# Zero fill of the score stacks by DMA, per-slot completion semaphores, and a re-timed dequantisation schedule across the attention-to-FFN boundary

A Trainium2 kernel in raw Bass, reviewed for correctness before it was run.

## The reference

~~~python
import numpy as np
import jax
import jax.numpy as jnp
def _softmax(x, axis=-1):
    return jax.nn.softmax(x, axis=axis)
def _gelu(x):
    return jax.nn.gelu(x, approximate=True)
def _silu(x):
    return jax.nn.silu(x)
def _sigmoid(x):
    return jax.nn.sigmoid(x)
def _layernorm(x, axis=-1, eps=1e-05):
    m = jnp.mean(x, axis=axis, keepdims=True)
    v = jnp.var(x, axis=axis, keepdims=True)
    return (x - m) / jnp.sqrt(v + eps)
def _scatter_add(tgt, idx, src, axis=0):
    return tgt.at[idx].add(src)
def _segment_sum(src, seg, n):
    return jax.ops.segment_sum(src, seg, n)
kernel_name = 'mk_seq_postln_d1_jaxref_r8_f42381'
def setup_inputs(seed: int=0):
    np.random.seed(seed)
    _w = jnp.asarray
    def _L0_attn_setup():
        import jax, jax.numpy as jnp
        import numpy as np
        HIDDEN = 512
        NUM_HEADS = 32
        HEAD_DIM = HIDDEN // NUM_HEADS
        def _fp8_roundtrip(x):
            return x.astype(jnp.float8_e4m3fn).astype(jnp.float32)
        key = jax.random.key(seed)
        ks = jax.random.split(key, 10)
        B, S = (2, 512)
        hidden_states = jax.random.normal(ks[0], (B, S, HIDDEN), dtype=jnp.float32)
        scale = 0.02
        def lin(kw, kb):
            w = jax.random.normal(kw, (HIDDEN, HIDDEN), dtype=jnp.float32) * scale
            b = jax.random.normal(kb, (HIDDEN,), dtype=jnp.float32) * scale
            return (w, b)
        wq, bq = lin(ks[1], ks[2])
        wk, bk = lin(ks[3], ks[4])
        wv, bv = lin(ks[5], ks[6])
        wl, bl = lin(ks[7], ks[8])
        wq, bq = (_fp8_roundtrip(wq), _fp8_roundtrip(bq))
        wk, bk = (_fp8_roundtrip(wk), _fp8_roundtrip(bk))
        wv, bv = (_fp8_roundtrip(wv), _fp8_roundtrip(bv))
        return {'hidden_states': hidden_states, 'wq': wq, 'bq': bq, 'wk': wk, 'bk': bk, 'wv': wv, 'bv': bv, 'wl': wl, 'bl': bl}
    _L0_attn_in = _L0_attn_setup()
    def _L0_ffn_setup():
        import jax, jax.numpy as jnp
        import numpy as np
        NF4_CODE = jnp.array([-1.0, -0.6961928009986877, -0.5250730514526367, -0.39491748809814453, -0.28444138169288635, -0.18477343022823334, -0.09105003625154495, 0.0, 0.07958029955625534, 0.16093020141124725, 0.24611230194568634, 0.33791524171829224, 0.44070982933044434, 0.5626170039176941, 0.7229568362236023, 1.0], dtype=jnp.float32)
        BLOCKSIZE = 64
        def nf4_quant_dequant(w):
            shape = w.shape
            flat = w.reshape(-1, BLOCKSIZE)
            absmax = jnp.max(jnp.abs(flat), axis=1, keepdims=True)
            normalized = flat / jnp.where(absmax == 0, 1.0, absmax)
            bounds = (NF4_CODE[:-1] + NF4_CODE[1:]) * 0.5
            idx = jnp.searchsorted(bounds, normalized)
            return (NF4_CODE[idx] * absmax).reshape(shape)
        key = jax.random.key(seed)
        k1, k2, k3, kx = jax.random.split(key, 4)
        D, H = (512, 1376)
        scale = 0.02
        w1 = jax.random.normal(k1, (H, D), jnp.float32) * scale
        w2 = jax.random.normal(k2, (H, D), jnp.float32) * scale
        w3 = jax.random.normal(k3, (D, H), jnp.float32) * scale
        x = jax.random.normal(kx, (2, 256, D), jnp.float32)
        return {'x': x, 'w1': w1, 'w2': w2, 'w3': w3}
    _L0_ffn_in = _L0_ffn_setup()
    _d = {'L0_attn_hidden_states': _L0_attn_in['hidden_states'], 'L0_attn_wq': _L0_attn_in['wq'], 'L0_attn_bq': _L0_attn_in['bq'], 'L0_attn_wk': _L0_attn_in['wk'], 'L0_attn_bk': _L0_attn_in['bk'], 'L0_attn_wv': _L0_attn_in['wv'], 'L0_attn_bv': _L0_attn_in['bv'], 'L0_attn_wl': _L0_attn_in['wl'], 'L0_attn_bl': _L0_attn_in['bl'], 'L0_ffn_w1': _L0_ffn_in['w1'], 'L0_ffn_w2': _L0_ffn_in['w2'], 'L0_ffn_w3': _L0_ffn_in['w3']}
    _x0 = _d['L0_attn_hidden_states']
    _d['L0_attn_hidden_states'] = jax.random.normal(jax.random.fold_in(jax.random.key(seed), 1), (4, 512, 512), dtype=_x0.dtype)
    del _x0
    return _d
def reference(L0_attn_hidden_states, L0_attn_wq, L0_attn_bq, L0_attn_wk, L0_attn_bk, L0_attn_wv, L0_attn_bv, L0_attn_wl, L0_attn_bl, L0_ffn_w1, L0_ffn_w2, L0_ffn_w3):
    def _L0_attn_ref(hidden_states, wq, bq, wk, bk, wv, bv, wl, bl):
        import jax, jax.numpy as jnp
        import numpy as np
        HIDDEN = 512
        NUM_HEADS = 32
        HEAD_DIM = HIDDEN // NUM_HEADS
        def _fp8_roundtrip(x):
            return x.astype(jnp.float8_e4m3fn).astype(jnp.float32)
        B, S, E = hidden_states.shape
        H, D = (NUM_HEADS, HEAD_DIM)
        q = (hidden_states @ wq.T + bq).reshape(B, S, H, D)
        k = (hidden_states @ wk.T + bk).reshape(B, S, H, D)
        v = (hidden_states @ wv.T + bv).reshape(B, S, H, D)
        latent = hidden_states @ wl.T + bl
        scores = jnp.einsum('bshd,bstd->bsht', q, k) / np.sqrt(D).astype(np.float32)
        probs = jax.nn.softmax(scores, axis=-1)
        context = jnp.einsum('bsht,bstd->bshd', probs, v).reshape(B, S, E)
        return context
    def _L0_ffn_ref(x, w1, w2, w3):
        import jax, jax.numpy as jnp
        import numpy as np
        NF4_CODE = jnp.array([-1.0, -0.6961928009986877, -0.5250730514526367, -0.39491748809814453, -0.28444138169288635, -0.18477343022823334, -0.09105003625154495, 0.0, 0.07958029955625534, 0.16093020141124725, 0.24611230194568634, 0.33791524171829224, 0.44070982933044434, 0.5626170039176941, 0.7229568362236023, 1.0], dtype=jnp.float32)
        BLOCKSIZE = 64
        def nf4_quant_dequant(w):
            shape = w.shape
            flat = w.reshape(-1, BLOCKSIZE)
            absmax = jnp.max(jnp.abs(flat), axis=1, keepdims=True)
            normalized = flat / jnp.where(absmax == 0, 1.0, absmax)
            bounds = (NF4_CODE[:-1] + NF4_CODE[1:]) * 0.5
            idx = jnp.searchsorted(bounds, normalized)
            return (NF4_CODE[idx] * absmax).reshape(shape)
        dq1 = nf4_quant_dequant(w1)
        dq2 = nf4_quant_dequant(w2)
        dq3 = nf4_quant_dequant(w3)
        gate = jnp.einsum('bsd,hd->bsh', x, dq1)
        up = jnp.einsum('bsd,hd->bsh', x, dq2)
        h = jax.nn.silu(gate) * up
        return jnp.einsum('bsh,dh->bsd', h, dq3)
    x = L0_attn_hidden_states
    x = _layernorm(x + _L0_attn_ref(x, L0_attn_wq, L0_attn_bq, L0_attn_wk, L0_attn_bk, L0_attn_wv, L0_attn_bv, L0_attn_wl, L0_attn_bl), axis=-1)
    x = _layernorm(x + _L0_ffn_ref(x, L0_ffn_w1, L0_ffn_w2, L0_ffn_w3), axis=-1)
    return x
_drawn_inputs = setup_inputs
def setup_inputs(seed=0):
    import zlib
    import numpy as np
    out = dict(_drawn_inputs(seed))
    spreads = {}
    factors = {'L0_attn_wq': 3.195,
     'L0_attn_bq': 8.0,
     'L0_attn_wk': 2.993,
     'L0_attn_bk': 8.0,
     'L0_attn_bv': 8.0}
    for name, (base, spread) in spreads.items():
        noise = np.random.default_rng([zlib.crc32(name.encode()), seed]).standard_normal(out[name].shape)
        drawn = base * np.exp(spread * noise) if base else spread * noise
        out[name] = jnp.asarray(drawn.astype(out[name].dtype))
    for name, factor in factors.items():
        out[name] = (out[name] * factor).astype(out[name].dtype)
    return out
~~~

## The kernel before

This version passed the check below.

Parts that the change does not touch are left out, as marked.

~~~python
from contextlib import ExitStack
import numpy as np
import concourse.bass as bass
from concourse import mybir
F32 = mybir.dt.float32
F32R = mybir.dt.float32r
BF16 = mybir.dt.bfloat16
ALU = mybir.AluOpType
ACT = mybir.ActivationFunctionType
AX = mybir.AxisListType
P = 128
NF4 = np.array([-1.0, -0.6961928009986877, -0.5250730514526367, -0.39491748809814453,
                -0.28444138169288635, -0.18477343022823334, -0.09105003625154495, 0.0,
                0.07958029955625534, 0.16093020141124725, 0.24611230194568634,
                0.33791524171829224, 0.44070982933044434, 0.5626170039176941,
                0.7229568362236023, 1.0], dtype=np.float32)
BOUNDS = (NF4[:-1] + NF4[1:]) * np.float32(0.5)
LEVELS = len(BOUNDS)
QBLOCK = 64
EPS = 1e-5
TINY = 1.2e-38
STEEP = float(2.0 ** 64)
# ... lines 23 to 25 left out
def layer_kernel(nc, x, wq, bq, wk, bk, wv, bv, w1, w2, w3, out):
    B, S, E = x.shape
    T = B * S
    KC = E // P
    H, D = 32, 16
    HID = w1.shape[0]
    NJ = -(-HID // P)
    HLAST = HID - (NJ - 1) * P
    Q4 = 4
    BK, TB = 512, 256
    NBK, NHB = T // BK, T // TB
    TI, GI = TB // Q4, 16
    NG = TI // GI
    GG = NHB * NG
    DV = D + 1
    MV = Q4 * DV
    Q_TERMS = (0, 1, 2, 0, 1, 0)
    K_TERMS = (0, 0, 0, 1, 1, 2)
    TS = TB + 16
    GROUPS = [range(0, 4), range(4, 8), range(8, 10), range(10, NJ)]
    NJG = 4
    ORDER = [(g, b if g % 2 == 0 else NBK - 1 - b) for g in range(len(GROUPS)) for b in range(NBK)]
    NBL = len(ORDER)
    LAST_G = NBL - NBK
    STEPS = [(n, j) for n in range(NBL) for j in GROUPS[ORDER[n][0]]]
    NS = len(STEPS)
    LAST_STEP = [max(s for s in range(NS) if STEPS[s][0] == n) for n in range(NBL)]
    FIRST_STEP = [min(s for s in range(NS) if STEPS[s][0] == n) for n in range(NBL)]
    FIRST_OF = [FIRST_STEP[NBK * g] for g in range(len(GROUPS))]
    LOADS = [n for n in range(NBL) if n < NBK or ORDER[n][1] not in (ORDER[n - 1][1], ORDER[n - 2][1], ORDER[n - 3][1])]
    DRAIN_AT = {}
# ... lines 57 to 61 left out
    UNITS = []
    for g, js in enumerate(GROUPS):
        UNITS += [("w", g, j) for j in js] + [("t", g, t) for t in range(2)]
    NU = len(UNITS)
# ... lines 66 to 73 left out
    def odd_width(g):
        return -(-(valid(g) + QBLOCK // 2) // QBLOCK) * QBLOCK
    def width(u):
        kind, g, _ = UNITS[u]
        return 2 * E if kind == "w" else even_width(g) + odd_width(g)
    def parts_of(u):
        kind, _, j = UNITS[u]
        return rows_of(j) if kind == "w" else P
    WMAX = max(width(u) for u in range(NU))
    NBMAX = WMAX // QBLOCK
    NY = 3
    NQK, NV, NPV = 5, 4, 4
    xf = x.rearrange("b s e -> (b s) e")
    of = out.rearrange("b s e -> (b s) e")
    w3_pairs = w3.rearrange("(r two) h -> r (two h)", two=2)
    qk_d = nc.dram_tensor("qk_parts", [2, NHB, 3 * E, TS], BF16, kind="Internal").ap()
    v_d = nc.dram_tensor("v_blocks", [NHB, E, TB], F32, kind="Internal").ap()
    dq_d = nc.dram_tensor("dequantised", [NU, P, WMAX], F32, kind="Internal").ap()
    x1_d = nc.dram_tensor("x1_parts", [NBK, P, 2, KC, BK], F32, kind="Internal").ap()
    FIRST_LOAD = 3 * KC * (NBK - 1) + 3
    LV_P = [1, 1, 1, 1, 1, 1, 1, 1, 2, 2, 2, 2] * NBK
    LV_A = [2] * GG
    for b in range(NBK - 1):
        LV_A[8 * b + 10:8 * b + 13] = [1, 1, 1]
    LV_F = [(1, 2)] * 4 + [(2, 2)] + [(1, 2)] * 2 + [(2, 3)] * 8 + [(2, 2)] * (FIRST_OF[2] - 15) + [(3, 3)] * 6
    LV_F += [(0, 0)] * (NS - len(LV_F))
    TURNS = [("w", 0, c) for c in range(KC)] + [("x", 0, c) for c in range(KC)]
    P_TURNS = {}
    for b in range(NBK):
        if b == 0:
            for c in range(KC):
                P_TURNS.setdefault(c, []).append(("w", 1, c))
                P_TURNS.setdefault(KC + c, []).append(("w", 2, c))
        if b + 1 < NBK:
            for c in range(KC):
                P_TURNS.setdefault(3 * KC * b + 2 * KC - 1 + c, []).append(("x", b + 1, c))
    for tau in range(3 * KC * NBK):
        TURNS += P_TURNS.get(tau, [])
    NPT = len(TURNS)
    HEADS = [range(0, 7), range(7, 14), range(14, 21), range(21, 28), range(28, 32)]
    CT_AT, XT_AT, MOMENTS_AT, NORM_AT, F_AT = {}, {}, {}, {}, {}
# ... lines 115 to 121 left out
    LATE = {8 * b + 8 + k: 8 * b + 13 for b in range(NBK - 1) for k in range(2)}
    CONTEXT_AT = {}
    for G in range(GG):
        CONTEXT_AT.setdefault(max(G + 3, LATE.get(G, 0)), []).append(G)
    for G in range(GG):
        TURNS += CT_AT.get(G, []) + XT_AT.get(G, [])
    T_UNITS = [u for u in range(NU0) if UNITS[u][0] == "t"]
    W_UNITS = [u for u in range(NU0) if UNITS[u][0] == "w"]
    TAIL_1 = [("f", u, s) for u in T_UNITS for s in range(2)]
    TAIL_2 = [("f", u, s) for u in W_UNITS[:2] for s in range(2)]
    TURNS += TAIL_1 + TAIL_2
    CT_LAST = [("ct", NBK - 1, k) for k in range(len(HEADS))]
    XT_LAST = [("xt", NBK - 1, c) for c in range(KC)]
    F_TURNS = {0: [("f", W_UNITS[2], 0), ("f", W_UNITS[2], 1), CT_LAST[0]],
               1: [("f", W_UNITS[3], 0), ("f", W_UNITS[3], 1), CT_LAST[1]],
               2: CT_LAST[2:4], 3: CT_LAST[4:], 5: XT_LAST[:2], 6: XT_LAST[2:]}
    MOMENTS_F, NORM_F = 3, 4
    done = 0
    finished = []
    for at, n in enumerate(LV_P + LV_A + [sum(p) for p in LV_F]):
        done += n
        while len(finished) < NU and done >= LEVELS * (len(finished) + 1):
            finished.append(at - len(LV_P) - len(LV_A))
    assert len(finished) == NU and finished[NU0 - 1] < -4
    RELOAD_AT = {}
    at = 7
    for u in range(NU0, NU):
        kind, g, _ = UNITS[u]
        back = finished[u] + 1
        if g == 1:
            back = max(back, 8 if kind == "t" else 4)
        else:
            back = max(back, FIRST_OF[g - 1] + 1)
        at = max(at, back + 1)
        if len(F_TURNS.get(at, [])) >= 2:
            at += 1
        F_TURNS.setdefault(at, []).extend(turns_of(u))
        RELOAD_AT.setdefault(back, []).append(u)
        assert at <= FIRST_OF[g] + (kind == "t"), (u, UNITS[u], at)
    for s in range(NS):
        TURNS += F_TURNS.get(s, [])
    TURN = {key: n for n, key in enumerate(TURNS)}
    HIGH = {key: n for n, key in enumerate(k for k in TURNS if k[0] != "ct")}
    with ExitStack() as both, ExitStack() as proj, ExitStack() as att:
        def sb(name, shape, dt, stack=both):
            return stack.enter_context(nc.sbuf_tensor(name, shape, dt))
        def sem(name):
            return both.enter_context(nc.semaphore(name))
        def bank(name, n):
            return both.enter_context(nc.psum_tensor(name, [P, n, 512], F32))
# ... lines 172 to 220 left out
        f3_lb = sb("f3_lb", [P, NJG, E], F32R)
        f3_hb = sb("f3_hb", [P, NJG, E], F32R)
        f1_a, f3_a, f1_b, f3_b = (f1_ha, f1_la), (f3_ha, f3_la), (f1_hb, f1_lb), (f3_hb, f3_lb)
        f1, f3 = (f1_a, f1_b), (f3_a, f3_b)
        ps_t = bank("ps_t", 2)
        ps_s = bank("ps_s", 2)
        ps_p = bank("ps_p", 4)
        s_ident = sem("s_ident")
        s_const = sem("s_const")
        s_vzero = sem("s_vzero")
        s_szero = sem("s_szero")
        s_pad = sem("s_pad")
        s_x = [sem(f"s_xin{b}") for b in range(NBK)]
        s_w = [sem(f"s_win{i}") for i in range(3)]
        s_bias = sem("s_bias")
        s_tr = sem("s_tr")
        s_th = sem("s_th")
        s_tl = sem("s_tl")
        s_proj = sem("s_proj")
        s_qh = sem("s_qh")
        s_qr = sem("s_qr")
# ... lines 242 to 264 left out
        s_stx = [sem(f"s_stx{i}") for i in range(2)]
        s_nld = [sem(f"s_nld{i}") for i in range(2)]
        s_nmax = sem("s_nmax")
        s_nden = sem("s_nden")
        s_nrec = sem("s_nrec")
        s_nnorm = sem("s_nnorm")
        s_ny = sem("s_ny")
        s_nacc = sem("s_nacc")
        s_dq = sem("s_dq")
        s_dst = sem("s_dst")
        s_rld = [sem(f"s_rld{u}") for u in range(NU)]
        s_ldx = [sem(f"s_ldx{i}") for i in range(2)]
        s_gate = sem("s_gate")
        s_up = sem("s_up")
        s_silu = sem("s_silu")
        s_hid = sem("s_hid")
        s_hh = sem("s_hh")
        s_hl = sem("s_hl")
        s_down = sem("s_down")
# ... lines 284 to 291 left out
        s_out = sem("s_out")
        def wait(eng, s, value):
            if value > 0:
                eng.wait_ge(s, value)
        def of_slot(n, slot, slots):
            return (n - slot + slots - 1) // slots
        def parts_stored(eng, tiles):
            for r in range(NQK):
                wait(eng, s_stq[r], 32 * of_slot(tiles, r, NQK))
        def values_stored(eng, tiles):
            for r in range(NV):
                wait(eng, s_stv[r], 16 * of_slot(tiles, r, NV))
        def x1_stored(eng, b):
            for r in range(2):
# ... lines 306 to 312 left out
        def down_over(eng, step):
# ... lines 314 to 316 left out
            else:
                eng.wait_ge(s_down, step + 1 - n)
        def load_stacks(eng, hb):
            for b in range(3):
                for i, terms in enumerate((Q_TERMS, K_TERMS)):
                    for half in range(2):
                        part = terms[3 * half + b]
                        eng.dma_start(stacks[hb % 2][i][64 * half + b:64 * half + 64:4].rearrange("r h t -> r (h t)"),
                                      qk_d[i, hb, part * E:(part + 1) * E].rearrange("(r h) t -> r (h t)", h=H)
                                      ).then_inc((s_ldq, s_ldk)[i][hb % 2], 16)
        def load_w(eng, i, q):
            eng.dma_start(wst[32 * q:32 * q + 32, i % 2],
# ... lines 329 to 360 left out
        def _(sp):
            loaded = [0]
            def load_unit():
# ... lines 364 to 367 left out
                kind, g, k = UNITS[u]
                wait(sp, s_ny, LEVELS * (u - 1))
                if kind == "w":
                    for w in range(2):
                        sp.dma_start(nf_w[0:parts_of(u), u % 2, E * w:E * w + E],
                                     (w1, w2)[w][P * k:P * k + parts_of(u), :]).then_inc(s_nld[u % 2], 16)
                else:
                    rows = w3_pairs[P * k:P * k + P]
                    first, n, odd = P * GROUPS[g][0], even_width(g), odd_width(g)
                    sp.dma_start(nf_w[:, u % 2, 0:n], rows[:, first:first + n]).then_inc(s_nld[u % 2], 16)
                    first += HID - QBLOCK // 2
                    sp.dma_start(nf_w[:, u % 2, n:n + odd], rows[:, first:first + odd]).then_inc(s_nld[u % 2], 16)
            def levels(n, state=[0]):
                state[0] += n
                while loaded[0] < NU and state[0] >= LEVELS * (loaded[0] - 1):
                    load_unit()
            def store_unit(u):
                sp.wait_ge(s_dq, u + 1)
                sp.dma_start(dq_d[u, 0:parts_of(u), 0:width(u)], nf_acc[0:parts_of(u), u % 2, 0:width(u)]).then_inc(s_dst, 16)
            stored = [0]
            def store_units(slot):
                while stored[0] < NU and finished[stored[0]] < slot:
                    store_unit(stored[0])
                    stored[0] += 1
            def reload(u):
                kind, g, k = UNITS[u]
                sp.wait_ge(s_dst, 16 * (u + 1))
                if g == 1 and kind == "t":
                    x1_stored(sp, NBK - 1)
                if g >= 2:
                    sp.wait_ge(s_sum, Q4 * NBK * (g - 1))
                if kind == "w":
                    at = P * (k - GROUPS[g][0])
                    for w in range(2):
                        sp.dma_start(f1[g % 2][1][0:parts_of(u), w, :, at:at + P].bitcast(F32),
                                     dq_d[u, 0:parts_of(u), E * w:E * w + E].rearrange("p (c k) -> p c k", c=KC)
                                     ).then_inc(s_rld[u], 16)
                else:
                    for r, first in enumerate((0, even_width(g) + QBLOCK // 2)):
                        home = f3[g % 2][1][:, :, TB * k + P * r:TB * k + P * r + P].bitcast(F32)
# ... lines 408 to 411 left out
                        if valid(g) % P:
                            sp.dma_start(home[:, whole, 0:valid(g) % P],
                                         dq_d[u, :, first + P * whole:first + valid(g)]).then_inc(s_rld[u], 16)
            def load_v(hb):
                for q in range(Q4):
                    sp.dma_start(v_bd[hb % 2][32 * q:32 * q + 32, DV * q:DV * q + D],
                                 v_d[hb].rearrange("(d t) s -> t d s", d=D)[:, :, TI * q:TI * q + TI]
                                 ).then_inc(s_ldv[hb % 2], 16)
            for q in range(2):
                load_w(sp, 0, q)
# ... lines 422 to 439 left out
            for tau in range(3 * KC * NBK + 1):
# ... lines 441 to 445 left out
                    for e in range(2):
                        sp.dma_start(qk_d[i, 2 * b + e].rearrange("(a f) t -> f a t", a=3)[P * m:P * m + P],
                                     qk_p[:, n % NQK, :, TB * e:TB * e + TS]).then_inc(s_stq[n % NQK], 16)
                elif tau:
                    m = k - 2 * KC
                    n = KC * b + m
                    sp.wait_ge(s_vev, n + 1)
                    sp.dma_start(v_d[2 * b:2 * b + 2, P * m:P * m + P].rearrange("e f t -> f e t"),
                                 v_t[:, n % NV].rearrange("p (e t) -> p e t", e=2)).then_inc(s_stv[n % NV], 16)
                store_units(tau - len(LV_P) - len(LV_A))
                if tau < len(LV_P):
                    levels(LV_P[tau])
                if tau == FIRST_LOAD:
                    parts_stored(sp, 2 * KC)
                    sp.wait_ge(s_szero, 2)
                    load_stacks(sp, 0)
                    values_stored(sp, KC)
                    sp.wait_ge(s_vzero, 1 + Q4)
                    load_v(0)
            sp.wait_ge(s_szero, 4)
            load_stacks(sp, 1)
            for G in range(GG):
                hb, g = divmod(G, NG)
                store_units(G - len(LV_A))
                levels(LV_A[G])
                if g == 1 and hb + 1 < NHB:
                    if hb:
                        sp.wait_ge(s_pv, NG * hb)
                    else:
                        sp.wait_ge(s_vzero, 2 + 2 * Q4)
                    values_stored(sp, KC * ((hb + 1) // 2 + 1))
                    load_v(hb + 1)
                if g == 3 and hb + 2 < NHB:
                    sp.wait_ge(s_score, NG * hb + NG)
                    parts_stored(sp, 2 * KC * ((hb + 2) // 2 + 1))
                    load_stacks(sp, hb + 2)
                if G == GG - NG:
                    sp.wait_ge(s_score, GG - NG)
                    for u in T_UNITS + W_UNITS:
                        reload(u)
                for key in XT_AT.get(G, []):
# ... lines 487 to 489 left out
            def load_x1(n):
                b = ORDER[n][1]
                if n < 2:
                    sp.wait_ge(s_score, GG)
                else:
                    sp.wait_ge(s_up, LAST_STEP[max(k for k in range(n) if ORDER[k][1] == (b + 2) % NBK)] + 1)
                x1_stored(sp, b)
                sp.dma_start(x1_hl[b % 2][:].bitcast(F32), x1_d[b]).then_inc(s_ldx[b % 2], 16)
            def store_out(n, q):
                b = ORDER[n][1]
                sp.wait_ge(s_o, Q4 * (n - LAST_G) + q + 1)
                for e in range(2):
                    t0 = BK * b + TB * e + TI * q
                    sp.dma_start(of[t0:t0 + TI, :], part[TI * e:TI * e + TI, Q4 * b + q]).then_inc(s_out, 16)
            load_x1(0)
            load_x1(1)
            for s in range(NS):
                n, j = STEPS[s]
                store_units(s)
                levels(sum(LV_F[s]))
                if s == 4:
                    sp.wait_ge(s_pv, GG)
                    sp.wait_ge(s_tr, TURN[CT_LAST[-1]] + 1)
                for u in RELOAD_AT.get(s, []):
                    reload(u)
                for key in F_TURNS.get(s, []):
                    if key[0] == "xt":
                        _, bb, c = key
                        sp.wait_ge(s_tl, TURN[key] + 1)
                        sp.dma_start(x1_d[bb, :, :, c], x1_st[:, c % 2].bitcast(F32)).then_inc(s_stx[c % 2], 16)
                for m in LOADS:
                    if m >= 2 and s == LAST_STEP[max(k for k in range(m) if ORDER[k][1] == (ORDER[m][1] + 2) % NBK)]:
                        load_x1(m)
                for m in DRAIN_AT.get(s, []):
# ... lines 524 to 531 left out
        def _(pool):
            pool.memset(qk_p[:, :, :, BK:], 0.0).then_inc(s_pad, 1)
            pool.memset(ident[:], 0.0).then_inc(s_ident, 1)
            pool.wait_ge(s_ident, 1)
            pool.affine_select(out=ident[:], in_=ident[:], compare_op=ALU.not_equal, fill=1.0, base=0,
                               pattern=[[-1, P]], channel_multiplier=1).then_inc(s_ident, 1)
            for i in range(LEVELS):
                pool.memset(bound_b[:, i:i + 1], -level_bound(i) * STEEP).then_inc(s_const, 1)
            pool.memset(half_neg[:], -0.5).then_inc(s_const, 1)
            pool.wait_ge(s_const, LEVELS + 1)
            level = [0]
            def normalise(u):
                p, w = parts_of(u), width(u)
                pool.wait_ge(s_nrec, u + 1)
                v = blocks(nf_w[0:p, u % 2, 0:w])
                pool.tensor_tensor(v, v, nf_rec[0:p, 0:w // QBLOCK].unsqueeze(2).to_broadcast(
                    [p, w // QBLOCK, QBLOCK]), ALU.mult).then_inc(s_nnorm, 1)
            def scale(u):
                p, w = parts_of(u), width(u)
                pool.wait_ge(s_nacc, LEVELS * (u + 1))
                acc = blocks(nf_acc[0:p, u % 2, 0:w])
                pool.tensor_tensor(acc, acc,
                                   nf_max[0:p, u % 2, 0:w // QBLOCK].unsqueeze(2).to_broadcast(
                                       [p, w // QBLOCK, QBLOCK]), ALU.mult).then_inc(s_dq, 1)
            def around(n):
                for at in range(level[0], min(level[0] + n, LEVELS * NU)):
                    u, i = divmod(at, LEVELS)
                    if i == 8 and u + 1 < NU:
                        normalise(u + 1)
                    if i == LEVELS - 1:
                        scale(u)
                level[0] = min(level[0] + n, LEVELS * NU)
            def clear(slot):
                if slot:
                    pool.wait_ge(s_vzero, 1 + Q4)
                    pool.wait_ge(s_ql, 2 * KC * NBK)
                    parts_stored(pool, 2 * KC * NBK)
                    values_stored(pool, KC * NBK)
                pool.memset(v_bd[slot][:], 0.0).then_inc(s_vzero, 1)
                pool.wait_ge(s_vzero, (1 + Q4) * slot + 1)
                for q in range(Q4):
                    pool.memset(v_bd[slot][32 * q:32 * q + 32, DV * q + D], 1.0).then_inc(s_vzero, 1)
                pool.wait_ge(s_vzero, (1 + Q4) * (slot + 1))
            def clear_stacks(slot):
                if slot:
                    pool.wait_ge(s_proj, 3 * KC * NBK)
                else:
                    pool.wait_ge(s_proj, 3 * KC * (NBK - 1))
                for st in stacks[slot]:
                    pool.memset(st[:].bitcast(F32), 0.0).then_inc(s_szero, 1)
            clear(0)
            normalise(0)
            for tau in range(3 * KC * NBK):
                if tau == 3 * KC * (NBK - 1):
                    clear_stacks(0)
                around(LV_P[tau])
            clear_stacks(1)
            clear(1)
            for G in range(GG):
                around(LV_A[G] // 2)
                if G in MOMENTS_AT:
                    b = MOMENTS_AT[G]
                    pool.wait_ge(s_ve, b + 1)
                    pool.tensor_tensor(rstd[:], ve[:], half_neg[:], ALU.pow).then_inc(s_rstd, 1)
                around(LV_A[G] - LV_A[G] // 2)
            for s in range(NS):
                around(LV_F[s][0])
                if s == MOMENTS_F:
                    pool.wait_ge(s_ve, NBK)
                    pool.tensor_tensor(rstd[:], ve[:], half_neg[:], ALU.pow).then_inc(s_rstd, 1)
                around(LV_F[s][1])
            for n in range(Q4 * NBK):
                q = n % Q4
                pool.wait_ge(s_ve2, n + 1)
                wait(pool, s_o, n - Q4 + 1)
                pool.tensor_tensor(rstd[:, q:q + 1], ve[:, q:q + 1], half_neg[:, 0:1], ALU.pow).then_inc(s_rstd2, 1)
        @block.scalar
        def _(act):
            level = [0]
            def steep(n):
                for at in range(level[0], min(level[0] + n, LEVELS * NU)):
                    u, i = divmod(at, LEVELS)
                    p, w = parts_of(u), width(u)
                    if i == 0:
                        act.wait_ge(s_nnorm, u + 1)
                    wait(act, s_nacc, at - NY + 1)
                    act.activation(nf_y[0:p, at % NY, 0:w], nf_w[0:p, u % 2, 0:w], ACT.Identity,
                                   bias=bound_b[0:p, i:i + 1], scale=STEEP).then_inc(s_ny, 1)
                level[0] = min(level[0] + n, LEVELS * NU)
            def high(key):
# ... lines 622 to 625 left out
                elif kind == "x":
                    if k >= 2:
                        act.wait_ge(s_proj, 3 * KC * (k - 1))
                    dst, src = x_hl[k % 2][:, 0, c], turn_bank(key)
                elif kind == "xt":
                    wait(act, s_stx[c % 2], 16 * (2 * k + c // 2))
                    dst, src = x1_st[:, c % 2, 0], turn_bank(key)
                else:
# ... lines 634 to 643 left out
            def part_high(n):
                b, k = divmod(n, 2 * KC)
                i, m = divmod(k, KC)
                tau = 3 * KC * b + k
                act.wait_ge(s_proj, tau + 1)
                wait(act, s_stq[n % NQK], 32 * (n // NQK))
                act.activation(qk_p[:, n % NQK, 0, 0:BK], ps_p[:, tau % 3], ACT.Identity,
                               bias=bias[:, i, m:m + 1]).then_inc(s_qh, 1)
# ... lines 652 to 655 left out
            def value(n):
                b, m = divmod(n, KC)
                tau = 3 * KC * b + 2 * KC + m
                act.wait_ge(s_proj, tau + 1)
                wait(act, s_stv[n % NV], 16 * (n // NV))
                act.activation(v_t[:, n % NV], ps_p[:, tau % 3], ACT.Identity, bias=bias[:, 2, m:m + 1]
                               ).then_inc(s_vev, 1)
# ... lines 663 to 666 left out
            def context(G):
# ... lines 668 to 670 left out
                if e == 0 and g == 0 and b:
                    act.wait_ge(s_tr, TURN[("ct", b - 1, len(HEADS) - 1)] + 1)
                at = TI * e + GI * g
                act.activation(ctx[:, :, at:at + GI],
# ... lines 675 to 714 left out
            for G in range(GG):
                for at in CONTEXT_AT.get(G, []):
                    context(at)
                steep(LV_A[G] // 2)
                exp(G)
                for key in XT_AT.get(G, []):
                    high(key)
                if G in NORM_AT:
                    norm_1(NORM_AT[G])
                steep(LV_A[G] - LV_A[G] // 2)
            context(GG - 3)
            for key in TAIL_1:
                high(key)
            context(GG - 2)
            for key in TAIL_2:
                high(key)
            context(GG - 1)
            for s in range(NS):
                n, j = STEPS[s]
                rows = rows_of(j)
                act.wait_ge(s_gate, s + 1)
                wait(act, s_hl, s - 1)
                act.activation(silu[0:rows, s % 2], ps_s[0:rows, 0], ACT.Silu).then_inc(s_silu, 1)
                steep(LV_F[s][0])
                act.wait_ge(s_hid, s + 1)
                if s >= 2:
                    down_over(act, s - 2)
                act.activation(hid_hl[0:rows, s % 2, 0], silu[0:rows, s % 2], ACT.Copy).then_inc(s_hh, 1)
                for key in F_TURNS.get(s, []):
                    if key[0] != "ct":
                        high(key)
# ... lines 746 to 756 left out
        def _(pe):
# ... lines 758 to 761 left out
            def turn(key):
                n = TURN[key]
                wait(pe, s_tl, n - 3 if n < NPT else n - 1)
                kind, k, c = key
                dst = turn_bank(key)
# ... lines 767 to 783 left out
                else:
                    u, s = k, c
                    kind, g, k = UNITS[u]
                    pe.wait_ge(s_rld[u], 64 if kind == "t" and valid(g) > P and valid(g) % P else 32)
                    if kind == "w":
                        rows, jj = rows_of(k), k - GROUPS[g][0]
# ... lines 790 to 799 left out
            def project(tau):
# ... lines 801 to 804 left out
                if k == 0:
                    pe.wait_ge(s_th, HIGH[("x", b, KC - 1)] + 1)
                    pe.wait_ge(s_tl, TURN[("x", b, KC - 1)] + 1)
                if b == 0 and m == 0:
                    pe.wait_ge(s_th, HIGH[("w", i, KC - 1)] + 1)
                    pe.wait_ge(s_tl, TURN[("w", i, KC - 1)] + 1)
                w, xx = w_hl[i], x_hl[b % 2]
                for c in range(KC):
                    t = three(ps_p[:, tau % 3], w[:, 0, c, m * P:(m + 1) * P], w[:, 1, c, m * P:(m + 1) * P],
                              xx[:, 0, c], xx[:, 1, c], c == 0, c == KC - 1)
                t.then_inc(s_proj, 1)
            def scores(G):
                hb, g = divmod(G, NG)
                if g == 0:
                    pe.wait_ge(s_ldq[hb % 2], 16 * 6 * (hb // 2 + 1))
                    pe.wait_ge(s_ldk[hb % 2], 16 * 6 * (hb // 2 + 1))
                wait(pe, s_ssub, G - 1)
                q_st, k_st = stacks[hb % 2]
                for i in range(GI):
                    for q in range(Q4):
                        s = q * TI + g * GI + i
                        t = pe.matmul(ps_s[32 * q:32 * q + 32, G % 2, i * H:(i + 1) * H],
                                      q_st[:, :, s], k_st[:, :, s], start=True, stop=True)
                t.then_inc(s_score, 1)
            def values(G):
                hb, g = divmod(G, NG)
                if G == 0:
                    pe.wait_ge(s_vev, KC * NBK)
                if g == 0:
                    pe.wait_ge(s_ldv[hb % 2], 16 * Q4 * (hb // 2 + 1))
                pe.wait_ge(s_probT, G + 1)
                wait(pe, s_ctx, G - NPV + 1)
                for i in range(GI):
                    t = pe.matmul(ps_p[0:MV, (G + 3) % NPV, i * H:(i + 1) * H], v_bd[hb % 2][:, :, g * GI + i],
                                  probT[:, G % 2, i], start=True, stop=True)
                t.then_inc(s_pv, 1)
            def gate_up(s):
# ... lines 842 to 844 left out
                if s == FIRST_STEP[n]:
                    pe.wait_ge(s_ldx[b % 2], 16 * sum(ORDER[m][1] % 2 == b % 2 for m in LOADS if m <= n))
                if n % NBK == 0:
                    last = ("f", UNITS.index(("w", g, j)), 1)
# ... lines 849 to 851 left out
                for w, s_done in enumerate((s_gate, s_up)):
                    if s == 0:
                        pe.wait_ge(s_ssub, GG)
                    wait(pe, (s_silu, s_hid)[w], s)
                    fh, fl = (t[:, w, :, jj * P:jj * P + rows] for t in f1[g % 2])
                    for c in range(KC):
# ... lines 858 to 860 left out
            def down(s):
# ... lines 862 to 873 left out
                for q in range(Q4):
                    if s == FIRST_STEP[n]:
                        wait(pe, s_drain, Q4 * (n - 1) + q + 1)
                    hh, hl = (hid_hl[0:rows, s % 2, a, q * P:(q + 1) * P] for a in range(2))
                    t = three(ps_p[:, q], hh, hl, fh, fl, s == FIRST_STEP[n], s == LAST_STEP[n])
# ... lines 879 to 915 left out
        def _(dve):
            level = [0]
            def biggest(u):
                p, w = parts_of(u), width(u)
                dve.wait_ge(s_nld[u % 2], 32 * (u // 2 + 1))
                wait(dve, s_dq, u - 1)
                dve.tensor_reduce(nf_max[0:p, u % 2, 0:w // QBLOCK], blocks(nf_w[0:p, u % 2, 0:w]), AX.X, ALU.max,
                                  apply_absolute_value=True).then_inc(s_nmax, 1)
# ... lines 924 to 928 left out
            def reciprocal(u):
                p, nb = parts_of(u), width(u) // QBLOCK
                dve.wait_ge(s_nden, u + 1)
                dve.reciprocal(nf_rec[0:p, 0:nb], nf_den[0:p, 0:nb]).then_inc(s_nrec, 1)
            BEFORE = {6: biggest, 7: denominator, 8: reciprocal}
            def lift(n):
                for at in range(level[0], min(level[0] + n, LEVELS * NU)):
                    u, i = divmod(at, LEVELS)
                    p, w = parts_of(u), width(u)
                    acc, y = nf_acc[0:p, u % 2, 0:w], nf_y[0:p, at % NY, 0:w]
                    dve.wait_ge(s_ny, at + 1)
                    if i == 0:
                        wait(dve, s_dst, 16 * (u - 1))
                        dve.tensor_scalar(acc, y, float(NF4[1]), float(NF4[0]), ALU.min, ALU.max
                                          ).then_inc(s_nacc, 1)
                    else:
                        dve.wait_ge(s_nacc, at)
                        dve.scalar_tensor_tensor(out=acc, in0=y, scalar=float(NF4[i + 1]), in1=acc,
                                                 op0=ALU.min, op1=ALU.max).then_inc(s_nacc, 1)
                    if i in BEFORE and u + 1 < NU:
                        BEFORE[i](u + 1)
                level[0] = min(level[0] + n, LEVELS * NU)
            def low(key):
                dve.wait_ge(s_th, HIGH[key] + 1)
                kind, k, c = key
# ... lines 954 to 977 left out
            def highest(G):
                dve.wait_ge(s_score, G + 1)
                dve.tensor_reduce(smax[:, G % 2], scores_of(G), AX.X, ALU.max).then_inc(s_smax, 1)
            def shift(G):
                dve.wait_ge(s_smax, G + 1)
                dve.tensor_tensor(prob[:, G % 2], scores_of(G), smax[:, G % 2].unsqueeze(2).to_broadcast([P, GI, H]),
                                  ALU.subtract).then_inc(s_ssub, 1)
            def swap(G):
                dve.wait_ge(s_exp, G + 1)
                wait(dve, s_pv, G - 1)
                dve.transpose(probT[:, G % 2].rearrange("p i h -> p (i h)"),
                              prob[:, G % 2].rearrange("p i h -> p (i h)")).then_inc(s_probT, 1)
# ... lines 990 to 1004 left out
            def moments(b):
                dve.wait_ge(s_y, len(HEADS) * (b + 1))
                for q in range(Q4):
                    dve.bn_stats(st6[:, q], part[:, Q4 * b + q]).then_inc(s_bn, 1)
# ... lines 1009 to 1037 left out
            for G in range(GG):
# ... lines 1039 to 1042 left out
                if G in NORM_AT:
                    mean_shift(NORM_AT[G])
                lift(LV_A[G] // 2)
                for key in CT_AT.get(G, []):
                    add_context(key)
                if G in MOMENTS_AT:
                    moments(MOMENTS_AT[G])
                for key in XT_AT.get(G, []):
                    low(key)
                lift(LV_A[G] - LV_A[G] // 2)
            swap(GG - 1)
            for key in TAIL_1 + TAIL_2:
                low(key)
            def drain(n):
                b = ORDER[n][1]
                for q in range(Q4):
                    dve.wait_ge(s_sum, Q4 * n + q + 1)
                    t = part[:, Q4 * b + q]
                    dve.tensor_tensor(t, ps_p[:, q], t, ALU.add).then_inc(s_drain, 1)
                    if n >= LAST_G:
                        a = Q4 * (n - LAST_G) + q + 1
                        dve.wait_ge(s_drain, Q4 * n + q + 1)
                        dve.bn_stats(st6[:, q], t).then_inc(s_bn2, 1)
# ... lines 1066 to 1102 left out
_INS = ["L0_attn_hidden_states", "L0_attn_wq", "L0_attn_bq", "L0_attn_wk", "L0_attn_bk", "L0_attn_wv",
        "L0_attn_bv", "L0_ffn_w1", "L0_ffn_w2", "L0_ffn_w3"]
def kernel(**inputs):
# ... lines 1106 to 1109 left out
    for name in _INS:
        a = np.ascontiguousarray(inputs[name])
        arrays[f"in_{name}"] = a
        args.append(nc.dram_tensor(f"in_{name}", a.shape, mybir.dt.from_np(a.dtype), kind="ExternalInput").ap())
    shape = inputs["L0_attn_hidden_states"].shape
    args.append(nc.dram_tensor("out_0", shape, F32, kind="ExternalOutput").ap())
# ... lines 1116 to 1119 left out
~~~

## The change

The score stacks need zeros only in every fourth partition, because the other three are overwritten by the loads of Q and K parts. The change therefore drops Pool's whole-stack memsets and copies those rows by DMA from the still-zero `v_bd_0`, then from `st_0` to `st_1`. The first stack load moves two slots earlier, and the zero and store semaphores are split per buffer slot. Five dequantisation levels move into the tail between attention and FFN (`LV_T`), the first FFN steps get lighter, and the last block's context, layernorm and transpose turns move one step later or more.

~~~diff
--- before.py
+++ after.py
@@ -89,14 +89,15 @@
     qk_d = nc.dram_tensor("qk_parts", [2, NHB, 3 * E, TS], BF16, kind="Internal").ap()
     v_d = nc.dram_tensor("v_blocks", [NHB, E, TB], F32, kind="Internal").ap()
     dq_d = nc.dram_tensor("dequantised", [NU, P, WMAX], F32, kind="Internal").ap()
     x1_d = nc.dram_tensor("x1_parts", [NBK, P, 2, KC, BK], F32, kind="Internal").ap()
-    FIRST_LOAD = 3 * KC * (NBK - 1) + 3
+    FIRST_LOAD = 3 * KC * (NBK - 1) + 1
     LV_P = [1, 1, 1, 1, 1, 1, 1, 1, 2, 2, 2, 2] * NBK
     LV_A = [2] * GG
     for b in range(NBK - 1):
         LV_A[8 * b + 10:8 * b + 13] = [1, 1, 1]
-    LV_F = [(1, 2)] * 4 + [(2, 2)] + [(1, 2)] * 2 + [(2, 3)] * 8 + [(2, 2)] * (FIRST_OF[2] - 15) + [(3, 3)] * 6
+    LV_T = (2, 3)
+    LV_F = [(1, 2)] * 2 + [(1, 1)] * 2 + [(1, 2)] + [(2, 2)] * (FIRST_OF[2] - 5) + [(3, 4)] * 4 + [(3, 3)] * 2
     LV_F += [(0, 0)] * (NS - len(LV_F))
     TURNS = [("w", 0, c) for c in range(KC)] + [("x", 0, c) for c in range(KC)]
     P_TURNS = {}
     for b in range(NBK):
@@ -131,26 +132,26 @@
     TAIL_2 = [("f", u, s) for u in W_UNITS[:2] for s in range(2)]
     TURNS += TAIL_1 + TAIL_2
     CT_LAST = [("ct", NBK - 1, k) for k in range(len(HEADS))]
     XT_LAST = [("xt", NBK - 1, c) for c in range(KC)]
-    F_TURNS = {0: [("f", W_UNITS[2], 0), ("f", W_UNITS[2], 1), CT_LAST[0]],
-               1: [("f", W_UNITS[3], 0), ("f", W_UNITS[3], 1), CT_LAST[1]],
-               2: CT_LAST[2:4], 3: CT_LAST[4:], 5: XT_LAST[:2], 6: XT_LAST[2:]}
-    MOMENTS_F, NORM_F = 3, 4
+    F_TURNS = {0: [("f", W_UNITS[2], 0), ("f", W_UNITS[2], 1)], 1: [("f", W_UNITS[3], 0), ("f", W_UNITS[3], 1)],
+               2: CT_LAST[:2], 3: CT_LAST[2:4], 4: CT_LAST[4:], 6: XT_LAST[:2], 7: XT_LAST[2:]}
+    MOMENTS_F, NORM_F = 4, 5
+    BEFORE_F = len(LV_P) + len(LV_A) + 1
     done = 0
     finished = []
-    for at, n in enumerate(LV_P + LV_A + [sum(p) for p in LV_F]):
+    for at, n in enumerate(LV_P + LV_A + [sum(p) for p in [LV_T] + LV_F]):
         done += n
         while len(finished) < NU and done >= LEVELS * (len(finished) + 1):
-            finished.append(at - len(LV_P) - len(LV_A))
-    assert len(finished) == NU and finished[NU0 - 1] < -4
+            finished.append(at - BEFORE_F)
+    assert len(finished) == NU and finished[NU0 - 1] < -5
     RELOAD_AT = {}
-    at = 7
+    at = 8
     for u in range(NU0, NU):
         kind, g, _ = UNITS[u]
         back = finished[u] + 1
         if g == 1:
-            back = max(back, 8 if kind == "t" else 4)
+            back = max(back, 9 if kind == "t" else 5)
         else:
             back = max(back, FIRST_OF[g - 1] + 1)
         at = max(at, back + 1)
         if len(F_TURNS.get(at, [])) >= 2:
@@ -226,10 +227,10 @@
         ps_s = bank("ps_s", 2)
         ps_p = bank("ps_p", 4)
         s_ident = sem("s_ident")
         s_const = sem("s_const")
-        s_vzero = sem("s_vzero")
-        s_szero = sem("s_szero")
+        s_vzero = [sem(f"s_vzero{i}") for i in range(2)]
+        s_szero = [sem(f"s_szero{i}") for i in range(2)]
         s_pad = sem("s_pad")
         s_x = [sem(f"s_xin{b}") for b in range(NBK)]
         s_w = [sem(f"s_win{i}") for i in range(3)]
         s_bias = sem("s_bias")
@@ -270,9 +271,9 @@
         s_nnorm = sem("s_nnorm")
         s_ny = sem("s_ny")
         s_nacc = sem("s_nacc")
         s_dq = sem("s_dq")
-        s_dst = sem("s_dst")
+        s_dst = [sem(f"s_dst{i}") for i in range(2)]
         s_rld = [sem(f"s_rld{u}") for u in range(NU)]
         s_ldx = [sem(f"s_ldx{i}") for i in range(2)]
         s_gate = sem("s_gate")
         s_up = sem("s_up")
@@ -382,17 +383,18 @@
                 while loaded[0] < NU and state[0] >= LEVELS * (loaded[0] - 1):
                     load_unit()
             def store_unit(u):
                 sp.wait_ge(s_dq, u + 1)
-                sp.dma_start(dq_d[u, 0:parts_of(u), 0:width(u)], nf_acc[0:parts_of(u), u % 2, 0:width(u)]).then_inc(s_dst, 16)
+                sp.dma_start(dq_d[u, 0:parts_of(u), 0:width(u)], nf_acc[0:parts_of(u), u % 2, 0:width(u)]
+                             ).then_inc(s_dst[u % 2], 16)
             stored = [0]
             def store_units(slot):
                 while stored[0] < NU and finished[stored[0]] < slot:
                     store_unit(stored[0])
                     stored[0] += 1
             def reload(u):
                 kind, g, k = UNITS[u]
-                sp.wait_ge(s_dst, 16 * (u + 1))
+                sp.wait_ge(s_dst[u % 2], 16 * (u // 2 + 1))
                 if g == 1 and kind == "t":
                     x1_stored(sp, NBK - 1)
                 if g >= 2:
                     sp.wait_ge(s_sum, Q4 * NBK * (g - 1))
@@ -451,29 +453,37 @@
                     n = KC * b + m
                     sp.wait_ge(s_vev, n + 1)
                     sp.dma_start(v_d[2 * b:2 * b + 2, P * m:P * m + P].rearrange("e f t -> f e t"),
                                  v_t[:, n % NV].rearrange("p (e t) -> p e t", e=2)).then_inc(s_stv[n % NV], 16)
-                store_units(tau - len(LV_P) - len(LV_A))
+                store_units(tau - BEFORE_F)
                 if tau < len(LV_P):
                     levels(LV_P[tau])
                 if tau == FIRST_LOAD:
+                    sp.wait_ge(s_proj, 3 * KC * (NBK - 1))
+                    sp.wait_ge(s_vzero[0], Q4)
+                    for st in st_0:
+                        sp.dma_start(st[3::4].rearrange("r h t -> r (h t)"),
+                                     v_bd_0[3::4].rearrange("r m t -> r (m t)").bitcast(BF16)).then_inc(s_szero[0], 16)
                     parts_stored(sp, 2 * KC)
-                    sp.wait_ge(s_szero, 2)
                     load_stacks(sp, 0)
                     values_stored(sp, KC)
-                    sp.wait_ge(s_vzero, 1 + Q4)
+                    sp.wait_ge(s_vzero[0], 2 * Q4)
                     load_v(0)
-            sp.wait_ge(s_szero, 4)
+            sp.wait_ge(s_proj, 3 * KC * NBK)
+            sp.wait_ge(s_szero[0], 16 * 2)
+            for st, zero in zip(st_1, st_0):
+                sp.dma_start(st[3::4].rearrange("r h t -> r (h t)"), zero[3::4].rearrange("r h t -> r (h t)")
+                             ).then_inc(s_szero[1], 16)
             load_stacks(sp, 1)
             for G in range(GG):
                 hb, g = divmod(G, NG)
-                store_units(G - len(LV_A))
+                store_units(G - len(LV_A) - 1)
                 levels(LV_A[G])
                 if g == 1 and hb + 1 < NHB:
                     if hb:
                         sp.wait_ge(s_pv, NG * hb)
                     else:
-                        sp.wait_ge(s_vzero, 2 + 2 * Q4)
+                        sp.wait_ge(s_vzero[1], 2 * Q4)
                     values_stored(sp, KC * ((hb + 1) // 2 + 1))
                     load_v(hb + 1)
                 if g == 3 and hb + 2 < NHB:
                     sp.wait_ge(s_score, NG * hb + NG)
@@ -500,15 +510,16 @@
                 sp.wait_ge(s_o, Q4 * (n - LAST_G) + q + 1)
                 for e in range(2):
                     t0 = BK * b + TB * e + TI * q
                     sp.dma_start(of[t0:t0 + TI, :], part[TI * e:TI * e + TI, Q4 * b + q]).then_inc(s_out, 16)
+            levels(sum(LV_T))
             load_x1(0)
             load_x1(1)
             for s in range(NS):
                 n, j = STEPS[s]
                 store_units(s)
                 levels(sum(LV_F[s]))
-                if s == 4:
+                if s == 5:
                     sp.wait_ge(s_pv, GG)
                     sp.wait_ge(s_tr, TURN[CT_LAST[-1]] + 1)
                 for u in RELOAD_AT.get(s, []):
                     reload(u)
@@ -562,39 +573,35 @@
                         scale(u)
                 level[0] = min(level[0] + n, LEVELS * NU)
             def clear(slot):
                 if slot:
-                    pool.wait_ge(s_vzero, 1 + Q4)
                     pool.wait_ge(s_ql, 2 * KC * NBK)
                     parts_stored(pool, 2 * KC * NBK)
                     values_stored(pool, KC * NBK)
-                pool.memset(v_bd[slot][:], 0.0).then_inc(s_vzero, 1)
-                pool.wait_ge(s_vzero, (1 + Q4) * slot + 1)
                 for q in range(Q4):
-                    pool.memset(v_bd[slot][32 * q:32 * q + 32, DV * q + D], 1.0).then_inc(s_vzero, 1)
-                pool.wait_ge(s_vzero, (1 + Q4) * (slot + 1))
-            def clear_stacks(slot):
-                if slot:
-                    pool.wait_ge(s_proj, 3 * KC * NBK)
-                else:
-                    pool.wait_ge(s_proj, 3 * KC * (NBK - 1))
-                for st in stacks[slot]:
-                    pool.memset(st[:].bitcast(F32), 0.0).then_inc(s_szero, 1)
+                    pool.memset(v_bd[slot][:, DV * q:DV * q + DV], 0.0).then_inc(s_vzero[slot], 1)
+            def ones(slot):
+                pool.wait_ge(s_vzero[slot], Q4)
+                for q in range(Q4):
+                    pool.memset(v_bd[slot][32 * q:32 * q + 32, DV * q + D], 1.0).then_inc(s_vzero[slot], 1)
+                pool.wait_ge(s_vzero[slot], 2 * Q4)
             clear(0)
             normalise(0)
             for tau in range(3 * KC * NBK):
-                if tau == 3 * KC * (NBK - 1):
-                    clear_stacks(0)
+                if tau == FIRST_LOAD:
+                    pool.wait_ge(s_szero[0], 16 * 2)
+                    ones(0)
                 around(LV_P[tau])
-            clear_stacks(1)
             clear(1)
+            ones(1)
             for G in range(GG):
                 around(LV_A[G] // 2)
                 if G in MOMENTS_AT:
                     b = MOMENTS_AT[G]
                     pool.wait_ge(s_ve, b + 1)
                     pool.tensor_tensor(rstd[:], ve[:], half_neg[:], ALU.pow).then_inc(s_rstd, 1)
                 around(LV_A[G] - LV_A[G] // 2)
+            around(sum(LV_T))
             for s in range(NS):
                 around(LV_F[s][0])
                 if s == MOMENTS_F:
                     pool.wait_ge(s_ve, NBK)
@@ -725,11 +732,13 @@
             context(GG - 3)
             for key in TAIL_1:
                 high(key)
             context(GG - 2)
+            steep(LV_T[0])
             for key in TAIL_2:
                 high(key)
             context(GG - 1)
+            steep(LV_T[1])
             for s in range(NS):
                 n, j = STEPS[s]
                 rows = rows_of(j)
                 act.wait_ge(s_gate, s + 1)
@@ -815,8 +824,9 @@
                 t.then_inc(s_proj, 1)
             def scores(G):
                 hb, g = divmod(G, NG)
                 if g == 0:
+                    pe.wait_ge(s_szero[hb % 2], 16 * 2)
                     pe.wait_ge(s_ldq[hb % 2], 16 * 6 * (hb // 2 + 1))
                     pe.wait_ge(s_ldk[hb % 2], 16 * 6 * (hb // 2 + 1))
                 wait(pe, s_ssub, G - 1)
                 q_st, k_st = stacks[hb % 2]
@@ -937,9 +947,9 @@
                     p, w = parts_of(u), width(u)
                     acc, y = nf_acc[0:p, u % 2, 0:w], nf_y[0:p, at % NY, 0:w]
                     dve.wait_ge(s_ny, at + 1)
                     if i == 0:
-                        wait(dve, s_dst, 16 * (u - 1))
+                        wait(dve, s_dst[u % 2], 16 * (u // 2))
                         dve.tensor_scalar(acc, y, float(NF4[1]), float(NF4[0]), ALU.min, ALU.max
                                           ).then_inc(s_nacc, 1)
                     else:
                         dve.wait_ge(s_nacc, at)
@@ -1050,10 +1060,14 @@
                 for key in XT_AT.get(G, []):
                     low(key)
                 lift(LV_A[G] - LV_A[G] // 2)
             swap(GG - 1)
-            for key in TAIL_1 + TAIL_2:
+            for key in TAIL_1:
                 low(key)
+            lift(LV_T[0])
+            for key in TAIL_2:
+                low(key)
+            lift(LV_T[1])
             def drain(n):
                 b = ORDER[n][1]
                 for q in range(Q4):
                     dve.wait_ge(s_sum, Q4 * n + q + 1)
~~~

## The check

The check is the build for the chip, then a run in the instruction-level simulator with its race detector on. The run must end, and the outputs must be finite and agree with the reference within bounds. The ways it can end:

A. it passes
B. a data race: two accesses to the same memory (SBUF, PSUM or DRAM) that nothing orders, a PSUM bank conflict among them
C. a semaphore race: a wait that different increments can meet, or an increment or clear that is not ordered with a wait and can change what the wait sees
D. deadlock or hang: instructions wait on each other for ever, whether the build finds the cycle, the simulator stops, or the run times out
E. NaN or inf turns up in an output or on the way
F. wrong values: finite, but they differ from the reference by more than the check allows
G. a read of memory that was never written or still holds another tile's data, or an access out of bounds
H. the build refuses the kernel: no space, an operand or instruction that the hardware rules do not allow, or a check of the builder such as low-precision accumulation
I. the chip stops the program with an error

## The review, before the run

Sizes: NBK=4, NHB=8, GG=32, NS=44, NU=19, FIRST_OF=[0,16,32,40], FIRST_LOAD=37.

**Zero fill, shapes.** `load_stacks` fills partitions 0, 1 and 2 mod 4 in both halves, so only `st[3::4]` is left. A stack row is 32·272 = 8704 bf16. A `v_bd_0` row is 68·64 = 4352 fp32, which is 8704 bf16 after the bitcast, so the copy covers the row exactly. Partitions are stepped only by dim 0, as the Trainium skill's SBUF page requires. The bitcast follows a flattening rearrange, so its last dim is contiguous.

**Zero fill, order.**
- Four memsets bring `s_vzero[0]` to 4, and SP waits for 4 before reading `v_bd_0`.
- Pool writes the ones only after `s_szero[0]` reaches 32, the full count of both copies. `load_v(0)` waits for 8.
- `st_0` reuses projection memory. SP keeps the old guard, `s_proj` ≥ 36, on its own stream ahead of both the zero copy and the loads.
- `st_1` waits for `s_proj` ≥ 48 and for `s_szero[0]`.
- PE gains `pe.wait_ge(s_szero[hb % 2], 16 * 2)` before each stack's scores. Through PE this also orders the read of `st_0` before the reloads at G=28, which wait for `s_score` ≥ 28.
- Zero copies and loads touch disjoint partitions.

**Deadlock at tau 37.** Pool waits for SP's copies, then SP waits for Pool's ones. SP has no unit to load there (50 levels, next threshold 60). Pool has only levels below 49 behind it, whose loads and stores SP has already issued. The chain closes.

**`s_dst` by parity.** Store u+2 needs `s_dq`, which needs the lift of unit u+2. That lift first waits `16 * (u // 2)` on its own parity, which proves store u landed. Two stores therefore never overlap on one semaphore. The reload's `16 * (u // 2 + 1)` is exact.

**Level counts.** 64 + 55 + 5 + 161 = 285 = 15·19. Act, DVE, Pool and SP all take the five `LV_T` levels. Unit 7 finishes in the tail (finished = -1) and is stored at s=0. Unit 5 finishes at -19, below -5. `BEFORE_F` = 81 agrees with `G - len(LV_A) - 1`.

**Tail.** SP loads unit 9 once `s_ny` ≥ 120. Act gives that in `steep(LV_T[0])`, after `context(30)`, before anything needs `load_x1`. Level 120 needs stores 0, 2, 4 and 6; store 6 goes out at G=24. `normalise(8)` ran at level 113, in G=29. DVE's lift between TAIL_1 and TAIL_2 needs only `context(30)`, which TAIL_2's highs already needed.

**Turns and reloads.** Units 6 to 18 turn at 8, 9, 10, 11, 13, 17, 21, 25, 28, 32, 35, 37, 39, and every assert holds (17 ≤ 17 and 32 ≤ 33 are the tightest). The SP guard, moments, norm, XT turns and reload floors all move by one together. The last XT stores go out at s=7, just before `load_x1(3)` in the same iteration, and block 3 is first used at step 12.

**Lost incidental order.** A context turn no longer sits in steps 0 and 1 to show PE that `context(31)` has finished reading `ps_p`. The `down(0)` operand still comes from Act's `s_hh`, which follows `context(31)` in Act's program.

**Least trusted place.** `(3, 4)` at steps 32 to 35 with NY=3. Act's fourth `steep` in the second half needs the first lift of DVE's second half of the same step; the old schedule never needed that. DVE must therefore reach its second lift first; its waits on the way include `s_hh`, the highs and `s_sum`. The visible Act code has the copy and the highs earlier, and drains wait on PE. No cycle appears, but part of the DVE loop is not shown. In the same steps, `normalise(17)` at level 248 precedes its use at 255, and `normalise(18)` at 263 precedes 270.

**Numerics and space.** The zeros have the same values and no buffer is added.

Chances: A 86%, B 4%, C 2%, D 4%, E 0.5%, F 1%, G 1%, H 1%, I 0.5%.
Forecast: A.

## The result

The version passed the check. It also gave the right result on a Trainium2 chip.

## An earlier try

An earlier version of this change failed with a semaphore race:

~~~text
SemaphoreRace: SP (I-534) waits for semaphore $165 s_dst >= 128, which can be met by SP (I-518) (incremented it to 128) and also by SP (I-527) (incremented it to 144): on hardware the wait may pass after either.
~~~

From that version to this one:

~~~diff
--- before.py
+++ after.py
@@ -266,19 +266,19 @@
         s_stx = [sem(f"s_stx{i}") for i in range(2)]
         s_nld = [sem(f"s_nld{i}") for i in range(2)]
         s_nmax = sem("s_nmax")
         s_nden = sem("s_nden")
         s_nrec = sem("s_nrec")
         s_nnorm = sem("s_nnorm")
         s_ny = sem("s_ny")
         s_nacc = sem("s_nacc")
         s_dq = sem("s_dq")
-        s_dst = sem("s_dst")
+        s_dst = [sem(f"s_dst{i}") for i in range(2)]
         s_rld = [sem(f"s_rld{u}") for u in range(NU)]
         s_ldx = [sem(f"s_ldx{i}") for i in range(2)]
         s_gate = sem("s_gate")
         s_up = sem("s_up")
         s_silu = sem("s_silu")
         s_hid = sem("s_hid")
         s_hh = sem("s_hh")
         s_hl = sem("s_hl")
         s_down = sem("s_down")
@@ -378,27 +378,28 @@
                     sp.dma_start(nf_w[:, u % 2, 0:n], rows[:, first:first + n]).then_inc(s_nld[u % 2], 16)
                     first += HID - QBLOCK // 2
                     sp.dma_start(nf_w[:, u % 2, n:n + odd], rows[:, first:first + odd]).then_inc(s_nld[u % 2], 16)
             def levels(n, state=[0]):
                 state[0] += n
                 while loaded[0] < NU and state[0] >= LEVELS * (loaded[0] - 1):
                     load_unit()
             def store_unit(u):
                 sp.wait_ge(s_dq, u + 1)
-                sp.dma_start(dq_d[u, 0:parts_of(u), 0:width(u)], nf_acc[0:parts_of(u), u % 2, 0:width(u)]).then_inc(s_dst, 16)
+                sp.dma_start(dq_d[u, 0:parts_of(u), 0:width(u)], nf_acc[0:parts_of(u), u % 2, 0:width(u)]
+                             ).then_inc(s_dst[u % 2], 16)
             stored = [0]
             def store_units(slot):
                 while stored[0] < NU and finished[stored[0]] < slot:
                     store_unit(stored[0])
                     stored[0] += 1
             def reload(u):
                 kind, g, k = UNITS[u]
-                sp.wait_ge(s_dst, 16 * (u + 1))
+                sp.wait_ge(s_dst[u % 2], 16 * (u // 2 + 1))
                 if g == 1 and kind == "t":
                     x1_stored(sp, NBK - 1)
                 if g >= 2:
                     sp.wait_ge(s_sum, Q4 * NBK * (g - 1))
                 if kind == "w":
                     at = P * (k - GROUPS[g][0])
                     for w in range(2):
                         sp.dma_start(f1[g % 2][1][0:parts_of(u), w, :, at:at + P].bitcast(F32),
                                      dq_d[u, 0:parts_of(u), E * w:E * w + E].rearrange("p (c k) -> p c k", c=KC)
@@ -941,19 +942,19 @@
                 dve.reciprocal(nf_rec[0:p, 0:nb], nf_den[0:p, 0:nb]).then_inc(s_nrec, 1)
             BEFORE = {6: biggest, 7: denominator, 8: reciprocal}
             def lift(n):
                 for at in range(level[0], min(level[0] + n, LEVELS * NU)):
                     u, i = divmod(at, LEVELS)
                     p, w = parts_of(u), width(u)
                     acc, y = nf_acc[0:p, u % 2, 0:w], nf_y[0:p, at % NY, 0:w]
                     dve.wait_ge(s_ny, at + 1)
                     if i == 0:
-                        wait(dve, s_dst, 16 * (u - 1))
+                        wait(dve, s_dst[u % 2], 16 * (u // 2))
                         dve.tensor_scalar(acc, y, float(NF4[1]), float(NF4[0]), ALU.min, ALU.max
                                           ).then_inc(s_nacc, 1)
                     else:
                         dve.wait_ge(s_nacc, at)
                         dve.scalar_tensor_tensor(out=acc, in0=y, scalar=float(NF4[i + 1]), in1=acc,
                                                  op0=ALU.min, op1=ALU.max).then_inc(s_nacc, 1)
                     if i in BEFORE and u + 1 < NU:
                         BEFORE[i](u + 1)
                 level[0] = min(level[0] + n, LEVELS * NU)
~~~

## Why

The check passed and a run on a Trainium2 chip gave the right result. Only one risky place also has a failing run beside it: the store semaphore.

**Stores and reloads.** The earlier try kept one `s_dst`, and the detector stopped on a wait for 128. That value is `16 * (u + 1)` for u = 7, so the waiter is the reload of unit 7. The 124 levels before the FFN loop, plus 3, 3, 2, 2 and 3 in steps 0 to 4, put unit 8's last level (the 135th) in step 4. `store_units(s)` therefore issues store 8 at s = 5. The floor `back = max(back, 9 if kind == "t" else 5)` puts the reloads of units 6 and 7 in that same iteration, after the store. Store 7 raises the counter to 128 and store 8 to 144, and nothing yet showed that store 7 had landed.

In the version before the change the floor was 4, so the reload of unit 7 came at s = 4, ahead of store 8 at s = 5. Moving that floor by one step exposed a weakness that the old order had hidden.

The parity split closes it. The reload of unit 7 now waits for 64 on `s_dst[1]`, that is stores 1, 3, 5 and 7. The next increment there is store 9. It waits on `s_dq`, hence on the lift of unit 9, whose first level waits `wait(dve, s_dst[u % 2], 16 * (u // 2))`, also 64. The reload of unit 6 does follow store 8 on `s_dst[0]`, but the same chain shows that 64 had been reached before store 8 was issued.

**Zero rows.** `v_bd_0` is a source of zeros only between its memsets and its ones. SP waits `sp.wait_ge(s_vzero[0], Q4)` before copying, and Pool waits `pool.wait_ge(s_szero[0], 16 * 2)` before `ones(0)`. Both copies share the semaphore, but the wait asks for their full total, so neither can stand in for the other. Had the ones stayed in `clear`, the copy would have carried the upper half of fp32 1.0, which is bf16 1.0, into stack rows that must be zero (not run).

**Coverage.** `load_stacks` writes residues 0, 1 and 2 of every four partitions and the copy writes residue 3. The row lengths agree: 68 · 64 fp32 is 8704 bf16, and 32 · 272 is 8704. The four memsets of 17 columns cover all 68.

**Stack readers.** SP issues `load_stacks(1)` right after the second zero copies without waiting for them. The partitions are disjoint, so the loads need no order against the copies; the reader does, and `pe.wait_ge(s_szero[hb % 2], 16 * 2)` supplies it. Without that line nothing would wait for the copies into `st_1` on their own semaphore before the first scores from it (not run). The reuse of projection memory stays guarded by `s_proj` at 36 and at 48 on SP.

**The exchange at tau 37.** SP issues both copies and the loads, and only then waits for `2 * Q4`. Pool waits for the copies before writing the ones. Both copies stand earlier in SP's program than SP's own wait, so these two waits form no cycle.

**Levels.** 64 + 55 + 5 + 161 is 285, or 15 · 19. SP, Pool, Act and DVE all take the five `LV_T` levels. Dropping them on one engine would shift that engine's levels against the others and against the store slots (not run).

The evidence does not settle which of the other guards is needed, because no run removed one. It also does not show whether the old DVE wait on a single counter would have been reported: the run named only SP's wait, and the version before the change passed with that DVE wait.

## On a chip

The passing version also gave the right result on a Trainium2 chip, but that shows nothing about timings that did not occur in that run. The Trainium skill's page on DMA says that when two DMAs in flight share a semaphore, a wait for the earlier one can pass before all its data has landed, as early completions of the later one fill the count. The earlier try was stopped in the simulator, and no chip run of it is shown.

## The review in hindsight

The forecast was right. The deciding step was "That lift first waits `16 * (u // 2)` on its own parity, which proves store u landed", with the conclusion "Two stores therefore never overlap on one semaphore". This is what separates the passing version from the earlier try.

The review did not ask what the single counter would have done under the new schedule. Putting store 8 and the reload of unit 7 in order at s = 5 would have shown that the moved reload floor made the single counter ambiguous.

The exchange at tau 37, the residue coverage and the level total were worked out with numbers. The place it trusted least, the `(3, 4)` steps with `NY` = 3, did hold; the review's account of the new dependency agrees with the lines shown, and it found no cycle.

## What to carry to other kernels

When a schedule moves a wait later, list the DMAs on the same semaphore that are now issued before that wait. If the later one can be in flight before anything shows that the earlier one landed, a wait for the earlier one's count alone is ambiguous. One semaphore per buffer slot removed this here because the next store from a slot is issued only after the slot's reuse has waited for the full count of its earlier stores. Trace that reuse wait with numbers, because the split rests on it.
